# A change to a kernel

A Trainium2 kernel in raw Bass for eight cores. Each change is traced through the code before it is run; then its result is given, and at the end why.

## The inputs

The reference program's inputs, by name, type and shape, before any split over the cores:

~~~text
L0_attn_x: float32 [8, 2048, 2048]
L0_attn_Wi: float32 [128, 2048]
L0_attn_Wo: float32 [2048, 128]
L0_attn_A_log: float32 [128, 16]
L0_attn_Wb: float32 [16, 128]
L0_attn_Wc: float32 [16, 128]
L0_attn_Wdt: float32 [128, 128]
L0_attn_b_dt: float32 [128]
L0_attn_Wg: float32 [128, 2048]
L0_ffn_w_norm: float32 [2048]
L0_ffn_w_gv: float32 [16384, 2048]
L0_ffn_w_out: float32 [2048, 8192]
~~~

## The kernel

This version passes the check below. Parts that the changes do not touch are left out, as marked.

~~~python
import contextlib
import itertools
import numpy as np
import concourse.bass as bass
import concourse.mybir as mybir
from concourse.bass_utils import run_bass_kernel_spmd
F32 = mybir.dt.float32
BF16 = mybir.dt.bfloat16
FP8 = mybir.dt.float8e4
FP16 = mybir.dt.float16
ALU = mybir.AluOpType
AF = mybir.ActivationFunctionType
AX = mybir.AxisListType
S = 2048
D = 2048
NSC = 128
KST = 16
H = 8192
TS = 512
NTS = S // TS
DC = D // 128
HC = H // 128
NT = S // 128
# ... lines 24 to 30 stand in the diff
NU = 2
NQS = 10
NW = 3
NSET = 2 * HC
GATE, VAL = 1, 0
PB, PD, PC, PA = range(4)
CH = (("P1", PA, "A11", "B11", True), ("P7", PD, "S3", "T3", True),
      ("P2", PB, "A12", "B21", True), ("P6", PA, "S2", "T2", False),
      ("P4", PD, "A22", "T4", False), ("P3", PC, "S4", "B22", True),
      ("P5", PA, "S1", "T1", False))
OX = (("P1", PA, "A11", "B11"), ("P7", PD, "S3", "T3"), ("P2", PB, "A12", "B21"),
      ("P4", PD, "A22", "T4"), ("P6", PA, "S2", "T2"), ("P3", PC, "S4", "B22"),
      ("P5", PA, "S1", "T1"))
FOLD = ((PA, 0, 0), (PD, 3, 1), (PB, 0, 2), (PD, 2, 3), (PA, 2, 4), (PC, 1, 5), (PA, 1, 6),
        (PA, 3, 6))
FOLD_PREV = {2: 0, 4: 3, 6: 5, 7: 1}
FOLD_END = (2, 4, 6, 7)
UOP = ("A11", "A21", "S3", "A12", "A22", "S1", "S2", "S4")
URUN = {"A11": 0, "S3": 1, "A12": 2, "A22": 3, "S2": 4, "S4": 5, "S1": 6}
WROW = {"B11": 0, "B22": 1, "B21": 2, "B12": 3, "T1": 4, "T2": 5, "T4": 6, "T3": 7}
NRUN = 32
NPAIR = 16
NUS = 11
AOP = {"A11": 0, "A12": 1, "A22": 2, "S1": 3, "S2": 4, "S3": 5, "S4": 6}
SUM, SSQ, MU, MU2, VAR, SD, RS, V1, V2, SD2, RI, GM, HM, RH, SR, SUMB = range(16)
def n_sign(jp, h, i):
    p = (0, 2, 1, 3)[i] if jp == 0 else i
    return 4 * (2 * jp + (h == VAL)) + p + 1
def n_wsum(jp, h, name):
    return 4 * (2 * jp + (h == VAL)) + {"S3": 1, "S1": 2, "S2": 3, "S4": 4}[name]
def n_prod(n, name):
    order = ("P1", "P2", "P7", "P6", "P4", "P3", "P5") if n == 0 else tuple(c[0] for c in CH)
    return 7 * n + order.index(name) + 1
def n_snap(n, name):
    return 4 * n + ("p1", "p7", "u2", "u4").index(name) + 1
def n_gate(n, v):
    return 2 * (n // 2) + v + 1
def front_loads():
    seq = [("wi",), ("wg",)] + [("xq", 0, c) for c in range(4)] + [("wo",)]
    g = [0]
    def act(n=1):
        for _ in range(n):
            if g[0] < 2 * HC - 2:
                seq.append(("act", g[0]))
                g[0] += 1
    def dve(keep=False):
        if g[0] < 2 * HC - (0 if keep else 2):
            seq.append(("keep" if keep else "dve", g[0]))
            g[0] += 1
    act(2)
    for t in range(NSTEP + 22):
        q, k = divmod(t, KST)
        if t < NSTEP and q + 1 < NTS and k in (1, 3, 5, 7):
            seq.append(("xq", q + 1, (k - 1) // 2))
        act(2 if t < NSTEP and t % 4 == 3 else 1)
        if t >= NSTEP + 8:
            dve()
    for _ in range(NTS):
        dve()
        act()
    while g[0] < 2 * HC - 2:
        act()
        dve()
    dve(True)
    dve(True)
    return seq
ABS_SETS = 44
def out_jobs(n):
    if n == ABS_SETS - 2:
        return 2 * HC - 6 * (ABS_SETS // 2 - 1)
    if n % 2:
        return 1 if n < ABS_SETS - 2 or n in (61, 77, 93, 109, 117) else 0
    if n >= NSET - 2:
        return 0
    return 5 if n < ABS_SETS else 3
WPASS = [int(c) for c in "00101010101010010101010101010111"]
def wpair(M):
    p = WPASS[M]
    return p, WPASS[:M].count(p)
def has_base(i):
# ... lines 111 to 134 left out
    return plan
UNIT_RUNS = [0, 0, 0, 3, 3, 3, 2, 3, 3, 2, 3, 3, 2, 3, 2]
def unit_range(r):
    a = sum(UNIT_RUNS[:r])
    return range(a, a + (UNIT_RUNS[r] if r < len(UNIT_RUNS) else 0))
def opair(G):
    return G if G < 8 else (G - 9) % 8
def n_om(r, x):
    return 7 * r + x + 1
def n_cb(r, k):
    return 8 * r + k + 1
def ulist(m):
    G, l = divmod(m, 8)
    return 2 * opair(G) + (l // 2) % 2, 4 * (G // 8) + 2 * (l // 4) + l % 2
def ustage(m):
    return m if m < 5 else (m - 5) % 3
def uturn(m):
    return 1 if m < 5 else (m - 5) // 3 + 1 + (ustage(m) < 3)
def n_ra(m):
    return m // 2 + 1
def n_rd(m):
    return (m + 1) // 2
def wslot(dp, x):
    return (0, 1, 2, 4, 5, 6, 3)[x] if dp == 0 else 7 + x
def half_loads():
    seq, o = [], 0
    for n in range(NSET):
        jp, s = divmod(n, 4)
        if n == 0:
            seq += [("gv", 0, VAL, i) for i in (0, 2, 1, 3)]
        if s in (1, 3) and jp + 1 < HC // 2:
            seq += [("gv", jp + 1, GATE if s == 1 else VAL, i) for i in range(4)]
        for i in range(out_jobs(n)):
            seq.append(("out", o))
            o += 1
    return seq
G_TILES = [(j, h) for j in range(2, HC) for h in (1, 0)] + [(0, 0), (1, 0), (0, 1), (1, 1)]
def build_program():
    nc = bass.Bass("TRN2", target_bir_lowering=False)
    st = contextlib.ExitStack()
    def din(name, shape):
        return nc.dram_tensor(name, shape, F32, kind="ExternalInput").ap()
    xq = din("xq", [NTS, 4, 128, 4 * TS])
    xn = din("xn", [NT, 128, D])
    wiT = din("wiT", [128, DC * NSC])
    wgT = din("wgT", [128, DC * NSC])
    wdtT = din("wdtT", [NSC, NSC])
    wbT = din("wbT", [NSC, KST])
    wcT = din("wcT", [NSC, KST])
    woT = din("woT", [NSC, D])
    alog = din("alog", [NSC, KST])
    bdt = din("bdt", [NSC, 1])
    wnrep = din("wnrep", [1, D])
    wgvt = din("wgvt", [HC, 2, 128, DC * 128])
    woutT = din("woutT", [HC, 128, D])
    out = nc.dram_tensor("out", [NT, 128, D], F32, kind="ExternalOutput").ap()
    u_sp = nc.dram_tensor("u_sp", [NT, HC // 2, 128, 256], F32, kind="Internal").ap()
    y_sp = nc.dram_tensor("y_sp", [NSC, S], F32, kind="Internal").ap()
    wo_sp = nc.dram_tensor("wo_sp", [NSC, D], BF16, kind="Internal").ap()
    qo_sp = nc.dram_tensor("qo_sp", [2, 8, 2, 128, 16, 256], BF16, kind="Internal").ap()
    r_sp = nc.dram_tensor("r_sp", [8, 2, 128, 4 * TS], F32, kind="Internal").ap()
    def sb(stack, name, shape, dt, side="left"):
        return stack.enter_context(nc.sbuf_tensor(name, shape, dt, side=side))
    def ps(stack, name, shape, dt=F32):
        return stack.enter_context(nc.psum_tensor(name, shape, dt))
    onesf = sb(st, "onesf", [128, 128], F32)
    identf = sb(st, "identf", [128, 128], F32)
    identb = sb(st, "identb", [128, 128], BF16)
    magn = sb(st, "magn", [128, 1], F32)
    magp = sb(st, "magp", [128, 1], F32)
    epsc = sb(st, "epsc", [128, 1], F32)
    nega = sb(st, "nega", [NSC, KST], F32)
    bdt_s = sb(st, "bdt_s", [NSC, 1], F32)
    accg = sb(st, "accg", [128, 2 * HC], F32)
    acco = sb(st, "acco", [128, 2 * HC], F32)
    red2 = sb(st, "red2", [128, 2], F32)
    wsc = sb(st, "wsc", [128, 8], F32)
    st1 = sb(st, "st1", [128, 16 * NT], F32)
    hcl = sb(st, "hcl", [128, NT], F32)
    c1c = sb(st, "c1c", [128, NT], F32)
# ... lines 215 to 223 stand in the diff
    wi_s = sb(sB, "wi_s", [128, DC * NSC], BF16, "right")
    wg_s = sb(sB, "wg_s", [128, DC * NSC], BF16, "right")
    wdt_s = sb(sB, "wdt_s", [NSC, NSC], BF16, "right")
    wdt_f = sb(sB, "wdt_f", [NSC, NSC], F32, "right")
    wbc_f = sb(sB, "wbc_f", [NSC, 2 * KST], F32, "right")
    wbc_b = sb(sB, "wbc_b", [NSC, 2 * KST], BF16, "right")
    alog_s = sb(sB, "alog_s", [NSC, KST], F32, "right")
    carry = sb(sB, "carry", [NSC, KST], F32, "right")
    zbf = sb(sB, "zbf", [NSC, 2 * TS], BF16, "right")
    gsil = sb(sB, "gsil", [NSC, 2 * TS], F32, "right")
    dt_s = sb(sB, "dt_s", [NSC, 2 * TS], F32, "right")
    w_s = sb(sB, "w_s", [NSC, 2 * TS], F32, "right")
    sp2 = sb(sB, "sp2", [NSC, TS], F32, "right")
    ak = sb(sB, "ak", [NSC, 3 * TS], F32, "right")
    uk = sb(sB, "uk", [NSC, 2 * TS], F32, "right")
    stk = sb(sB, "stk", [NSC, 2 * TS], F32, "right")
    pk = sb(sB, "pk", [NSC, 2 * TS], F32, "right")
    yf = sb(sB, "yf", [NSC, TS], F32, "right")
# ... lines 242 to 248 stand in the diff
    c1b = sb(sQ, "c1b", [128, S], F32, "right")
    sA.close()
    Tb = sb(sQ, "Tb", [128, 3 * 8 * TS], FP16, "right")
    sA = contextlib.ExitStack()
    dg = sb(sA, "dg", [128, 2 * TS], F32)
    sA.close()
    sR.close()
    sF = contextlib.ExitStack()
    wop = sb(sF, "wop", [128, NW * 7 * 1024], FP8)
    wa21 = sb(sF, "wa21", [128, 1024], FP8)
    sn = sb(sF, "sn", [128, 4 * TS], F32)
    sg = sb(sF, "sg", [128, 4 * TS], F32)
    Mx = sb(sF, "Mx", [128, S], F32)
    ub = sb(sF, "ub", [128, NU * 2 * TS], F32)
    qs = sb(sF, "qs", [128, NQS * 1024], FP8)
    sF.close()
    s2 = contextlib.ExitStack()
    lt1 = sb(s2, "lt1", [128, 4 * TS], F32)
    wqF = sb(s2, "wqF", [128, 6 * 16 * TS], FP8)
    lt0 = sb(s2, "lt0", [128, 4 * TS], F32)
    s2.close()
    sQ.close()
    pA = contextlib.ExitStack()
    pz = ps(pA, "pz", [NSC, TS])
    pg = ps(pA, "pg", [NSC, TS])
    pb = ps(pA, "pb", [NSC, TS])
    pc = ps(pA, "pc", [NSC, TS])
    py = ps(pA, "py", [NSC, TS])
    pwo = ps(pA, "pwo", [128, 2 * TS])
    ptr = ps(pA, "ptr", [128, D // 2], BF16)
    pA.close()
    pF = contextlib.ExitStack()
    pvg = ps(pF, "pvg", [128, 8 * TS])
    pF.close()
    def sem(name):
        return st.enter_context(nc.semaphore(name))
    s_small, s_wn, s_ysp, s_y0 = sem("small"), sem("wn"), sem("ysp"), sem("y0")
    s_const, s_vconst, s_wdt, s_nega0, s_nega = (sem(n) for n in (
        "const", "vconst", "wdt", "nega0", "nega"))
    rfull = [sem(f"rfull{i}") for i in range(RING)]
    rfree = [sem(f"rfree{i}") for i in range(RING)]
    xfull = [sem(f"xfull{i}") for i in range(NX)]
    s_zg, s_zb, s_gs, s_dtm, s_ln, s_dt, s_w = (sem(n) for n in (
        "zg", "zb", "gs", "dtm", "ln", "dt", "w"))
    s_ak, s_uk, s_st, s_p, s_pb, s_pc, s_yacc, s_cy = (sem(n) for n in (
        "ak", "uk", "st", "p", "pb", "pc", "yacc", "cy"))
    s_yf, s_ybf, s_pwo, s_add, s_sq, s_var, s_v2, s_rt, s_rnd, s_qb, s_ptr, s_q1 = (
        sem(n) for n in ("yf", "ybf", "pwo", "add", "sq", "var", "v2", "rt", "rnd", "qb", "ptr",
                         "q1"))
    s_T, s_dg, s_cm, s_c1, s_red, s_tot, s_mean = (sem(n) for n in (
        "T", "dg", "cm", "c1", "red", "tot", "mean"))
    s_act, s_dve, s_pool = sem("act"), sem("dve"), sem("pool")
    hfull = [sem(f"hfull{i}") for i in range(NHALF)]
    s_ts, s_tsd, s_sign, s_wsum, s_oabs, s_qo, s_so = (sem(n) for n in (
        "ts", "tsd", "sign", "wsum", "oabs", "qo", "so"))
    ufree = [sem(f"us{i}") for i in range(NU)]
    ofree = [sem(f"os{i}") for i in range(NQS)]
    s_tw, s_wnp, s_wnc = sem("tw"), sem("wnp"), sem("wnc")
    s_pr, s_sn, s_x, s_yc, s_g, s_silu, s_u, s_ua, s_mx0, s_mx = (sem(n) for n in (
        "pr", "sn", "x", "yc", "g", "silu", "u", "ua", "mx0", "mx"))
    s_ored, s_otot, s_ord = sem("ored"), sem("otot"), sem("ord")
    wfull = [sem(f"wf{i}") for i in range(14)]
    ust = [sem(f"ust{i}") for i in range(5)]
    ltin = [sem(f"lnt{i}") for i in range(2)]
    rin = [sem(f"rin{i}") for i in range(3)]
    rout = [sem(f"rout{i}") for i in range(2)]
    outd = [sem(f"out{i}") for i in range(3)]
    uin = [sem(f"uin{i}") for i in range(2)]
    uout = [sem(f"uout{i}") for i in range(2)]
    s_y0b, s_wo2, s_om, s_cb, s_yl, s_mu, s_q2d, s_us, s_tu, s_sq2, s_xl, s_last = (sem(n) for n in (
        "y0b", "wo2", "om", "cb", "yl", "mu", "q2d", "us", "tu", "sq2", "xl", "last"))
# ... lines 320 to 326 stand in the diff
    R0 = -(len(FL) - 2) % RING
    def rslot(m):
        return (R0 + m) % RING
    def rturn(m):
        return (m - (rslot(m) - R0) % RING) // RING + 1
    HL = half_loads()
    HM_ = {what: m for m, what in enumerate(HL)}
    def hslot(m):
        return (4 + m) % NHALF
    def hturn(m):
        return (m - (hslot(m) - 4) % NHALF) // NHALF + 1
    def hap(m):
        return ring[:, hslot(m) * 1024:(hslot(m) + 1) * 1024]
    def col(kind, i, n=1):
        return st1[:, kind * NT + i:kind * NT + i + n]
    def half(buf, q):
        return buf[:, (q % 2) * TS:(q % 2 + 1) * TS]
    def akb(t):
        return ak[:, (t % 3) * TS:(t % 3 + 1) * TS]
    def rs(i):
        return res[:, (i % NX) * D:(i % NX + 1) * D]
    def qbi(i):
        return qb[:, (i % 2) * D:(i % 2 + 1) * D]
    xbf = q1[:].bitcast(BF16)
    def xb(q, c):
        return xbf[:, (q * DC + 4 * c) * TS:(q * DC + 4 * c + 4) * TS]
    T_OF = (Ta, Tb)
    def bop(p, name):
        B = lambda kh, q: q1[:, ((2 * p + q) * DC + 8 * kh) * TS:
                             ((2 * p + q) * DC + 8 * kh + 8) * TS]
        if name[0] == "T" and name != "T4":
            i = int(name[1]) - 1
            return T_OF[p][:, i * 8 * TS:(i + 1) * 8 * TS]
        return {"B11": B(0, 0), "B12": B(0, 1), "T4": B(0, 1), "B21": B(1, 0),
                "B22": B(1, 1)}[name]
    def n_T(p, name):
        return 4 * p + {"T3": 1, "T1": 2, "T2": 3, "T4": 4}[name]
    def aop(jp, h, name):
        c = ((2 * jp + (h == VAL)) % NW * 7 + AOP[name]) * 1024
        return wop[:, c:c + 1024]
    def wsrc(jp, h, i):
        return wgvt[2 * jp + i // 2, h][:, (i % 2) * 1024:(i % 2 + 1) * 1024]
    def osrc(i):
        return woutT[i // 2][:, (i % 2) * 1024:(i % 2 + 1) * 1024]
    def tsrc(i):
        (p, c), k = wpair(i // 4), i % 4
        h = k in (1, 3)
        return woutT[32 * p + c + (16 if k in (1, 2) else 0)][:, h * 1024:(h + 1) * 1024]
    def qsl(i):
        return qs[:, (i % NQS) * 1024:(i % NQS + 1) * 1024]
    def n_wfree(jp, h):
        if h == GATE:
            return n_prod(4 * (jp - 2) + 3, "P5") if jp >= 2 else 0
        return n_prod(4 * (jp - 1) + 2, "P5") if jp >= 1 else 0
    def bank(h, b):
        c = ((0 if h == GATE else 4) + b) * TS
        return pvg[:, c:c + TS]
    def bank2(h, b):
        c = ((0 if h == GATE else 4) + b) * TS
        return pvg[:, c:c + 2 * TS]
    def snap_of(i):
        return sn[:, i * TS:(i + 1) * TS]
    def two(buf, v):
        return buf[:, 2 * v * TS:(2 * v + 2) * TS]
    def ubm(m):
        return ub[:, (m % NU) * 2 * TS:(m % NU + 1) * 2 * TS]
    def four(ap):
        return ap.rearrange("p (j t w) -> p j t w", j=2, t=4)
    def quarter(n, v):
        return 2 * ((n // 2) % 2) + v
    s2b = c1b
    yr, wo2 = ring[:, 3072:4096].bitcast(BF16), ring[:, 4096:5120].bitcast(BF16)
    lt2 = ring[:, 3072:5120]
    ta32 = Ta[:, 0:4 * D].bitcast(F32)
    dg2 = ta32[:, D:2 * D]
    wst = Ta[:, 6144:8192].bitcast(FP8)
    q18 = q1[:].bitcast(FP8)
    uslots = [Ta[:, 8192:10240], Ta[:, 10240:12288], Tb[:, 8192:10240], Tb[:, 10240:12288],
              Tb[:, 4096:6144], Tb[:, 6144:8192], Tb[:, 0:2048], Tb[:, 2048:4096],
              Ta[:, 0:2048], Ta[:, 4096:6144], Ta[:, 2048:4096]]
    def uop(G, name):
        return uslots[(8 * G + UOP.index(name)) % NUS]
    def wop2(i):
        o, i = (q18, i) if i < 8 else (wqF, i - 8)
        return o[:, i * 8192:(i + 1) * 8192]
    def stc(m):
        k = ustage(m)
        return ring[:, k * 1024:(k + 1) * 1024] if k < 3 else q1[
            :, 12288 + (k - 3) * 2048:12288 + (k - 2) * 2048].bitcast(F32)
    def lts(r):
        return ((lt0[:], lt1[:])[r % 2] if r < 16 else (lt0[:], lt1[:], lt2)[(r - 16) % 3])
    def ltb(r, b):
        return lts(r)[:, b * TS:(b + 1) * TS]
    def obank(r, b):
        return bank(GATE if r % 2 == 0 else VAL, b)
    def rbank(k, b):
        return bank(GATE, ((PB, PD), (PB, PC))[k][b])
    def unit_bank(t):
        return wst[:, (t % 2) * 2048:(t % 2 + 1) * 2048]
    def n_us(G, name):
        return 4 * G + {"S3": 1, "S1": 2, "S2": 3, "S4": 4}[name]
    def round_wait(e, m):
        e.wait_ge(s_q2, n_ra(m))
        if m >= 1:
            e.wait_ge(s_q2d, n_rd(m))
    def slot_wait(e, G, k):
        idx = 8 * G + k
        if idx >= NUS:
            g, name = (idx - NUS) // 8, UOP[(idx - NUS) % 8]
            if name == "A21":
                e.wait_ge(s_us, 4 * g + 2)
            else:
                e.wait_ge(s_om, n_om(2 * g + 1, URUN[name]))
        elif idx < 2:
            e.wait_ge(s_pr, n_prod(NSET - 3, "P5"))
        elif idx < 8:
            e.wait_ge(s_pr, n_prod(NSET - 1, ("P7", "P6", "P5")[idx // 2 - 1]))
        elif idx == 9:
            e.wait_ge(s_rows, 4)
        else:
            e.wait_ge(s_yr, 1 if idx == 8 else 2)
    def wn_bank(c):
        return (pwo[:, 0:TS], pwo[:, TS:2 * TS], pb[:], pc[:])[c]
    def tile_step(t):
        now = divmod(t - 16, 8) if 16 <= t < 16 + NT * 4 else (None, None)
        old = divmod(t - 24, 8) if t >= 24 and (t - 24) % 8 < 6 and (t - 24) // 8 < NT // 2 else (
            None, None)
        return now, old
    LASTS = NSTEP + 22
    def sp_program(e):
        src = {"wi": lambda w: wiT, "wg": lambda w: wgT, "wo": lambda w: woT,
               "xq": lambda w: xq[w[1], w[2]]}
        for m, what in enumerate(FL):
            if rturn(m) > 1:
                e.wait_ge(rfree[rslot(m)], rturn(m) - 1)
# ... lines 462 to 470 stand in the diff
            half_free(e, HL[m])
        for i in range(NU):
            e.wait_ge(ufree[i], 16 * sum(m % NU == i for m in range(HC)))
        for m in range(3):
            load_u(e, m)
        e.dma_start(out=wo2, in_=wo_sp).then_inc(s_wo2, 16)
        for i in range(118, 128):
            e.wait_ge(ofree[i % NQS], 16 * n_all(i))
        load_x(e, 0)
        e.wait_ge(s_pr, n_prod(NSET - 3, "P5"))
        load_w(e, 0, 0, 0)
        e.dma_start(out=ta32[:, 0:1024], in_=y_sp[:, 0:1024]).then_inc(s_y0, 16)
        load_w(e, 0, 0, 1)
        for m in (3, 4):
            load_u(e, m)
        load_w(e, 0, 0, 2)
        e.dma_start(out=ta32[:, 1024:2048], in_=y_sp[:, 1024:2048]).then_inc(s_y0b, 16)
        e.wait_ge(s_pr, n_prod(NSET - 1, "P1"))
        load_w(e, 0, 0, 3)
        e.wait_ge(s_pr, n_prod(NSET - 1, "P2"))
        load_w(e, 0, 0, 4)
        for m in range(5, 8):
            load_u(e, m)
        e.wait_ge(s_pr, n_prod(NSET - 1, "P4"))
        load_w(e, 0, 0, 5)
        round_wait(e, 4)
        load_w(e, 0, 0, 6)
        e.wait_ge(s_pr, n_prod(NSET - 1, "P3"))
        load_w(e, 0, 1, 0)
        e.wait_ge(s_pr, n_prod(NSET - 1, "P5"))
        load_x(e, 1)
        load_w(e, 0, 1, 1)
        e.wait_ge(s_x, NSET)
        e.wait_ge(s_yc, NSET)
        load_w(e, 0, 1, 2)
        load_u(e, 8)
        e.wait_ge(s_mx, NSET)
        load_w(e, 0, 1, 3)
        load_u(e, 9)
        e.wait_ge(s_tr2, 2)
        load_w(e, 0, 1, 4)
        e.wait_ge(s_ua, NSET)
        for i in range(NU):
            e.wait_ge(ufree[i], 16 * sum(m % NU == i for m in range(NSET)))
        load_w(e, 0, 1, 5)
        load_w(e, 0, 1, 6)
        load_u(e, 10)
        for m in (11, 12):
            load_u(e, m)
        load_x(e, 2)
        for m in range(13, 19):
            load_u(e, m)
        load_u(e, 19)
        load_x(e, 3)
        for m in range(20, 23):
            load_u(e, m)
        for r in range(3, 14):
            load_u(e, 4 * r + 11)
            load_u(e, 4 * r + 12)
            load_x(e, r + 1)
            load_u(e, 4 * r + 13)
            load_u(e, 4 * r + 14)
        load_u(e, 67)
        w_again(e, 14, 0)
        load_u(e, 68)
        w_again(e, 14, 1)
        load_x(e, 15)
        w_again(e, 14, 2)
        load_u(e, 69)
        w_again(e, 14, 3)
        load_u(e, 70)
        w_again(e, 14, 4)
        w_again(e, 14, 5)
        load_u(e, 71)
        w_again(e, 14, 6)
        load_u(e, 72)
        w_again(e, 15, 0)
        load_u(e, 73)
        w_again(e, 15, 1)
        load_u(e, 74)
# ... lines 551 to 620 left out
    def pe_program(e):
        def zg_mm(q, c):
            m = FM[("xq", q, c)]
            e.wait_ge(rfree[rslot(m)], rturn(m))
            if c == 0:
                if q == 0:
                    e.wait_ge(rfree[rslot(1)], rturn(1))
# ... lines 628 to 646 left out
        def wo_mm(i, h):
# ... lines 648 to 650 left out
            if i == 0 and h == 0:
                m = FM[("wo",)]
                e.wait_ge(rfree[rslot(m)], rturn(m))
# ... lines 654 to 660 left out
        def trans(i, h):
# ... lines 662 to 665 left out
            for k in range(8):
                r = e.transpose(ptr[:, k * 128:(k + 1) * 128],
                                qbi(i)[:, (8 * h + k) * 128:(8 * h + k + 1) * 128], identb[:])
            r.then_inc(s_ptr, 1)
# ... lines 670 to 683 left out
        for t in range(LASTS):
# ... lines 685 to 701 left out
            (g, s), (go, so) = tile_step(t)
# ... lines 703 to 712 left out
            if go is not None:
                a, b = 2 * go, 2 * go + 1
                if 1 <= so < 5:
                    trans(*((a, 0), (a, 1), (b, 0), (b, 1))[so - 1])
# ... lines 717 to 858 left out
    def dve_program(e):
# ... lines 860 to 868 left out
        def cast(what, o):
            m = FM[what]
            e.wait_ge(rfull[rslot(m)], 16 * rturn(m))
            e.tensor_copy(out=o, in_=rap[rslot(m)]).then_inc(rfree[rslot(m)], 1)
        def abs_tile(kind):
# ... lines 874 to 878 left out
            e.wait_ge(rfull[rslot(m)], 16 * rturn(m))
            r = e.tensor_reduce(out=accg[:, i:i + 1], in_=rap[rslot(m)], axis=AX.X, op=ALU.add,
                                apply_absolute_value=True)
            if kind == "dve":
                r.then_inc(rfree[rslot(m)], 1)
            else:
                keep_n.append(mark(r))
        g_order = [(m, w[1]) for m, w in enumerate(FL) if w[0] in ("dve", "keep")]
# ... lines 887 to 943 left out
        def add_res(i, h):
            r = rs(i)[:, h * 1024:(h + 1) * 1024]
# ... lines 946 to 950 left out
        def mean(i0):
# ... lines 952 to 954 left out
            done(e.tensor_scalar_mul(out=c(MU), in0=c(SUM), scalar1=1.0 / D))
            done(e.tensor_mul(out=c(MU2), in0=c(MU), in1=c(MU)))
        def stats(i0):
            c = lambda k: col(k, i0, 2)
            e.wait_ge(s_sq, i0 + 2)
            e.scalar_tensor_tensor(out=c(VAR), in0=c(SSQ), scalar=1.0 / D, in1=c(MU2),
# ... lines 961 to 968 left out
        def g_of(i):
            if i == 0:
                e.wait_ge(s_wnc, 4)
            e.wait_ge(s_sq, i + 1)
            done(e.scalar_tensor_tensor(out=rs(i), in0=rs(i), scalar=col(MU, i), in1=wnb[:],
                                        op0=ALU.subtract, op1=ALU.mult))
            g_marks[i] = mark(e.tensor_reduce(out=col(GM, i), in_=rs(i), axis=AX.X, op=ALU.max,
# ... lines 976 to 987 left out
        def round_up(i):
            e.tensor_scalar(out=rs(i), in0=rs(i), scalar1=col(SR, i), scalar2=MAGIC, op0=ALU.mult,
# ... lines 990 to 1007 left out
        for t in range(LASTS):
# ... lines 1009 to 1013 left out
            (g, s), (go, so) = tile_step(t)
# ... lines 1015 to 1035 left out
            if go is not None and so == 0:
                round_up(2 * go + 1)
# ... lines 1038 to 1066 left out
        last_act = max(m for m, w in enumerate(FL) if w[0] == "act")
        e.wait_ge(rfree[rslot(last_act)], rturn(last_act))
# ... lines 1069 to 1071 left out
        done(e.tensor_scalar(out=wsc[:, 0:1], in0=pwo[:, 0:1], scalar1=1.0 / (2 * H * D),
# ... lines 1073 to 1136 left out
        def mean_out():
            e.wait_ge(s_otot, 1)
            e.tensor_scalar(out=wsc[:, 3:4], in0=bank(GATE, PC)[:, 0:1], scalar1=1.0 / (H * D),
# ... lines 1140 to 1259 left out
        def ln_stats(G):
# ... lines 1261 to 1266 left out
            done(e.tensor_scalar_mul(out=c(MU), in0=c(SUM), scalar1=1.0 / D))
# ... lines 1268 to 1272 left out
            e.scalar_tensor_tensor(out=c(VAR), in0=c(SSQ), scalar=1.0 / D, in1=c(MU2),
# ... lines 1274 to 1284 left out
        for i in (0, 2):
            a = ring[:, i * 1024:(i + 1) * 1024]
# ... lines 1287 to 1414 left out
            fold(r, 0)
            if ahead:
                mul(m + 2)
            if r >= 18 and r % 2 == 0:
                ln_stats(G - 1)
            fold(r, 1)
            for t in itertools.islice(todo, 1):
                unit(t)
            if r >= 18 and r % 2 == 0:
                ln_out(G - 1)
            fold(r, 2)
            if ahead:
                mul(m + 3)
                round_here(m + 3)
            fold(r, 3)
            for t in itertools.islice(todo, 1):
                unit(t)
            if ahead and r % 2:
                usum(G + 1, "S1")
                usum(G + 1, "S2")
            elif ahead:
                usum(G + 1, "S3")
            fold(r, 4)
            if ahead and r % 2:
                usum(G + 1, "S4")
            fold(r, 5)
            for t in todo:
                unit(t)
            fold(r, 6)
            if r >= 16:
                fold(r, 7)
        ln_stats(NPAIR - 1)
        ln_out(NPAIR - 1)
    def act_program(e):
        n_chain = [0]
        def done(r):
            n_chain[0] += 1
            r.then_inc(s_act, 1)
            e.wait_ge(s_act, n_chain[0])
        g_order = [(m, w[1]) for m, w in enumerate(FL) if w[0] == "act"]
        g_next = [0]
        def abs_tile(n=1):
            for _ in range(n):
                if g_next[0] >= len(g_order):
                    return
                m, i = g_order[g_next[0]]
                g_next[0] += 1
                e.wait_ge(rfull[rslot(m)], 16 * rturn(m))
                e.activation(out=rap[rslot(m)], in_=rap[rslot(m)], func=AF.Abs,
                             accum_out=accg[:, i:i + 1]).then_inc(rfree[rslot(m)], 1)
        def xload(i):
            if i < NT:
                e.dma_start(out=rs(i), in_=xn[i]).then_inc(xfull[i % NX], 16)
        def zg_out(q):
            e.wait_ge(s_zg, q + 1)
            if q >= 2:
                e.wait_ge(s_pc, 16 * (q - 1))
            e.copy(out=half(zbf, q), in_=pz[:]).then_inc(s_zb, 1)
            if q >= 2:
                e.wait_ge(s_yf, q - 1)
            e.activation(out=half(gsil, q), in_=pg[:], func=AF.Silu).then_inc(s_gs, 1)
        def softplus(q):
            d = half(dt_s, q)
            e.wait_ge(s_dtm, q + 1)
            if q == 0:
                e.wait_ge(s_small, 80)
            if q >= 2:
                e.wait_ge(s_ak, 16 * (q - 1))
            e.activation(out=d, in_=pg[:], func=AF.Relu, bias=bdt_s[:])
            if q >= 1:
                e.wait_ge(s_dt, q)
            done(e.activation(out=sp2[:], in_=pg[:], func=AF.Abs, bias=bdt_s[:]))
            r = e.activation(out=sp2[:], in_=sp2[:], func=AF.Exp, scale=-1.0)
            if q == 0:
                n_chain[0] += 1
                r.then_inc(s_act, 1)
                e.activation(out=nega[:], in_=alog_s[:], func=AF.Exp).then_inc(s_nega0, 1)
                e.wait_ge(s_act, n_chain[0])
            else:
                done(r)
# ... lines 1495 to 1503 stand in the diff
            e.wait_ge(s_v2 if k else s_var, i0 // 2 + 1)
            if i0 == 0 and k == 0:
                e.wait_ge(s_vconst, 4)
            e.activation(out=c(SD2 if k else SD), in_=c(V2 if k else VAR), func=AF.Sqrt,
                         bias=epsc[:]).then_inc(s_rt, 1)
        def round_down(i):
            e.wait_ge(s_rnd, i + 1)
            if i >= 2:
                e.wait_ge(s_ptr, 2 * (i - 2) + 2)
            e.activation(out=qbi(i), in_=rs(i), func=AF.Identity, bias=magn[:]).then_inc(s_qb, 1)
        def trans_out(i, h):
            ts, c0 = i // 4, (i % 4) * 128
            o = q1[:, (ts * DC + 8 * h) * TS:(ts * DC + 8 * h + 8) * TS].rearrange(
                "p (k w) -> p k w", k=8)[:, :, c0:c0 + 128]
            e.wait_ge(s_ptr, 2 * i + h + 1)
            e.copy(out=o, in_=ptr.ap().rearrange("p (k w) -> p k w", k=8)).then_inc(s_q1, 1)
        for i in range(NX):
            xload(i)
        e.wait_ge(s_wnp, 4)
        for c in range(4):
            e.copy(out=wnb[:, c * TS:(c + 1) * TS], in_=wn_bank(c)).then_inc(s_wnc, 1)
        zg_out(0)
        softplus(0)
        abs_tile(2)
        for t in range(LASTS):
            q, k = divmod(t, KST)
            if t < NSTEP and q + 1 < NTS:
                if k == 10:
# ... lines 1532 to 1548 stand in the diff
                    round_down(a + so)
                    e.wait_ge(s_qb, a + so + 1)
                    xload(a + so + NX)
                else:
                    trans_out(*((a, 0), (a, 1), (b, 0), (b, 1))[so - 2])
        for b in range(NTS):
            abs_tile(1)
            if b == 0:
                e.wait_ge(s_yacc, NSTEP)
                e.wait_ge(s_ysp, 16 * (NTS + 1))
            e.wait_ge(s_cm, b + 1)
            e.copy(out=c1b[:, b * TS:(b + 1) * TS], in_=(pb, pc)[b % 2][:]).then_inc(s_c1, 1)
        while g_next[0] < len(g_order):
            abs_tile(1)
        e.wait_ge(s_mean, 1)
        def sign(jp, h, i, a):
            o = aop(jp, h, ("A11", "A12", None, "A22")[i]) if i != 2 else wa21[:]
            if i == 2 and (jp, h) != (0, GATE):
                e.wait_ge(s_wsum, n_wsum(jp, h, "S1") - 4)
            if i == 0 and n_wfree(jp, h):
                e.wait_ge(s_pr, n_wfree(jp, h))
            e.activation(out=o, in_=a, func=AF.Sign, bias=magn[:], saturate=False).then_inc(
                s_sign, 1)
        n_scaled = [2]
        def tern(jp, h, i):
            n_scaled[0] += 1
            e.wait_ge(s_ts, n_scaled[0])
            sign(jp, h, i, hap(HM_[("gv", jp, h, i)]))
        def abs_out(i):
            m = HM_[("out", i)]
            e.wait_ge(hfull[hslot(m)], 16 * hturn(m))
            e.activation(out=hap(m), in_=hap(m), func=AF.Abs,
                         accum_out=acco[:, i:i + 1]).then_inc(s_oabs, 1)
        def store_base(i):
            (p, c), k = wpair(i // 4), i % 4
            e.wait_ge(s_qo, i + 1)
            e.dma_start(out=qo_sp[p, k, :, :, c, :].rearrange("d p w -> p d w"),
                        in_=qsl(i).bitcast(BF16).rearrange("p (d w) -> p d w", d=2)).then_inc(
                            ofree[i % NQS], 16)
        def store_sums(M):
            z = wpair(M)[1]
            for n, k in enumerate((0, 3, 1, 2)):
                i = 4 * M + k
                e.wait_ge(s_tw, 4 * z + n + 1)
                e.dma_start(out=qo_sp[0, 4 + k, :, :, z, :].rearrange("d p w -> p d w"),
                            in_=qsl(i).bitcast(BF16).rearrange("p (d w) -> p d w", d=2)).then_inc(
                                ofree[i % NQS], 16)
        def tern_out(i):
            m = HM_[("out", 2 * HC + i)]
            e.wait_ge(hfull[hslot(m)], 16 * hturn(m))
            if i == 0:
                e.wait_ge(s_so, 1)
            r = e.activation(out=hap(m), in_=hap(m), func=AF.Identity, scale=wsc[:, 4:5],
                             bias=magp[:])
            n_chain[0] += 1
            r.then_inc(s_act, 1)
            if i >= 1 and has_base(i - 1):
                store_base(i - 1)
            if i >= 9 and (i - 9) % 4 == 0 and WPASS[(i - 9) // 4] == 0:
                store_sums((i - 9) // 4)
            e.wait_ge(s_act, n_chain[0])
            if i >= NQS:
                e.wait_ge(ofree[i % NQS], 16 * n_before(i))
            e.activation(out=qsl(i), in_=hap(m), func=AF.Sign, bias=magn[:],
                         saturate=False).then_inc(s_qo, 1)
        SN = {"p1": (0, "P1", PA), "u2": (1, "P6", PA), "u4": (2, "P5", PA), "p7": (3, "P7", PD)}
        def snap(n, name):
            i, prod, b = SN[name]
            e.wait_ge(s_pr, n_prod(n, prod))
            if n >= 1:
                e.wait_ge(s_x if i < 2 else s_yc, n)
            e.copy(out=snap_of(i), in_=bank(1 - n % 2, b)).then_inc(s_sn, 1)
        def through(n, v):
            h, m, q = 1 - n % 2, 2 * (n // 2) + v, quarter(n, v)
            if h == GATE:
                e.wait_ge(s_g, n_gate(n, v))
                e.activation(out=two(sg, v), in_=two(sg, v), func=AF.Silu).then_inc(s_silu, 1)
            else:
                e.wait_ge(s_u, m + 1)
                e.dma_start(out=u_sp[4 * q:4 * q + 4, n // 4].rearrange("t p w -> p t w"),
# ... lines 1629 to 1647 left out
        for x, i in enumerate((0, 2, 1, 3)):
# ... lines 1649 to 1652 left out
            sign(0, GATE, i, ring[:, i * 1024:(i + 1) * 1024])
# ... lines 1654 to 1697 left out
        def squares(r, k):
# ... lines 1699 to 1707 left out
            e.activation(out=wst[:, 0:1024].bitcast(BF16), in_=ltb(r, blk), func=AF.Square,
# ... lines 1709 to 1751 left out
    def pool_program(e):
# ... lines 1753 to 1763 left out
        e.wait_ge(rfree[rslot(m)], rturn(m))
# ... lines 1765 to 1777 left out
        for t in range(LASTS):
            q, k = divmod(t, KST)
            if t < NSTEP and q + 1 < NTS and k in (1, 3, 5, 7):
                c = (k - 1) // 2
                m = FM[("xq", q + 1, c)]
                e.wait_ge(rfull[rslot(m)], 16 * rturn(m))
                e.tensor_copy(out=xb(q + 1, c), in_=rap[rslot(m)]).then_inc(rfree[rslot(m)], 1)
# ... lines 1785 to 1797 left out
        for i in (1, 3):
            scale(ring[:, i * 1024:(i + 1) * 1024])
# ... lines 1800 to 1845 left out
    st.close()
    return nc
def kernel(L0_attn_x, L0_attn_Wi, L0_attn_Wo, L0_attn_A_log, L0_attn_Wb,
# ... lines 1849 to 1856 left out
    shared = {
# ... lines 1858 to 1860 left out
        "wnrep": f(a(L0_ffn_w_norm).reshape(1, D)),
        "wgvt": f(W4.transpose(1, 0, 4, 3, 2).reshape(HC, 2, 128, DC * 128)),
        "woutT": f(a(L0_ffn_w_out).T.reshape(HC, 128, D)),
# ... lines 1864 to 1866 left out
    for b in range(B):
# ... lines 1868 to 1870 left out
        m["xn"] = f(x[b]).reshape(NT, 128, D)
        in_maps.append(m)
    res = run_bass_kernel_spmd(nc, in_maps, core_ids=list(range(B)))
    out = np.empty((B, S, D), np.float32)
    for b in range(B):
        out[b] = np.asarray(res.results[b]["out"]).reshape(S, D)
    return out
~~~

## The check

Each version is built for the chip and then run in the instruction-level simulator with its race detector on. The run must end, and the outputs must be finite and agree with the reference within bounds. A version can fail by a data race, a semaphore race, a deadlock, NaN or inf, wrong values, a read of memory that it has not written, or a refusal by the build. The simulator fills memory that was never written with NaN and refuses most reads of bytes that still belong to an earlier tile.

## Change 1, to the kernel above

~~~diff
--- before.py
+++ after.py
@@ -24,7 +24,7 @@
 EPS = 1e-5
 QB = 127.0
 MAGIC = 12582912.0
-RING = 4
+RING = 5
 NX = 4
 NSTEP = NTS * KST
 NHALF = 5
@@ -215,9 +215,12 @@
     c2c = sb(st, "c2c", [128, NT], F32)
     sQ = contextlib.ExitStack()
     q1 = sb(sQ, "q1", [128, NTS * DC * TS], FP16)
+    sW = contextlib.ExitStack()
+    ringw = sb(sW, "ringw", [128, RING * 2048], F32)
+    sW.close()
     ring = sb(sQ, "ring", [128, NHALF * 1024], F32)
     sR = contextlib.ExitStack()
-    ringb = sb(sR, "ringb", [128, 2 * 2048], F32)
+    ringb = sb(sR, "ringb", [128, RING * 2048 - NHALF * 1024], F32)
     sA = contextlib.ExitStack()
     sB = contextlib.ExitStack()
     wo_s = sb(sA, "wo_s", [NSC, D], BF16)
@@ -242,7 +245,6 @@
     ybf = sb(sA, "ybf", [NSC, 2 * TS], BF16)
     res = sb(sA, "res", [128, NX * D], F32)
     qb = sb(sA, "qb", [128, 2 * D], BF16)
-    sqj = sb(sA, "sqj", [128, D], BF16)
     wnb = sb(sA, "wnb", [128, D], F32)
     sB.close()
     Ta = sb(sQ, "Ta", [128, 3 * 8 * TS], FP16, "right")
@@ -320,7 +322,8 @@
     s_tr2, s_red2, s_dgs, s_rows, s_s2b, s_yr = (sem(n) for n in (
         "tr2", "red2", "dgs", "rows", "s2b", "yr"))
     s_q2, s_var2, s_sd2, s_fin = (sem(n) for n in ("q2", "var2", "sd2", "fin"))
-    rap = [ring[:, 0:2048], ring[:, 2048:4096], ringb[:, 0:2048], ringb[:, 2048:4096]]
+    rap = [ring[:, 0:2048], ring[:, 2048:4096], ringw[:, 4096:6144], ringb[:, 1024:3072],
+           ringb[:, 3072:5120]]
     FL = front_loads()
     FM = {what[:2] if what[0] in ("act", "dve", "keep") else what: m
           for m, what in enumerate(FL)}
@@ -462,9 +465,12 @@
             e.dma_start(out=rap[rslot(m)], in_=src[what[0]](what) if what[0] in src
                         else wgvt[G_TILES[what[1]]]).then_inc(rfull[rslot(m)], 16)
         for m, what in enumerate(HL):
-            if 1 <= m <= 4:
+            if m == 0:
+                k = max(k for k in range(len(FL)) if rslot(k) == 2)
+                e.wait_ge(rfree[2], rturn(k))
+            elif m <= 4:
                 e.wait_ge(s_sign, n_sign(0, GATE, hslot(m)))
-            elif m > 4:
+            else:
                 half_free(e, HL[m - NHALF])
             half_load(e, m, what)
         for m in range(len(HL) - NHALF, len(HL)):
@@ -1495,9 +1501,9 @@
             e.activation(out=sp2[:], in_=sp2[:], func=AF.Ln, bias=1.0).then_inc(s_ln, 1)
         def square(i):
             e.wait_ge(s_add, 2 * i + 2)
-            if i >= 1:
-                e.wait_ge(s_sq, i)
-            e.activation(out=sqj[:], in_=rs(i), func=AF.Square,
+            if i >= 2:
+                e.wait_ge(s_ptr, 2 * (i - 2) + 2)
+            e.activation(out=qbi(i), in_=rs(i), func=AF.Square,
                          accum_out=col(SSQ, i)).then_inc(s_sq, 1)
         def root(i0, k):
             c = lambda kind: col(kind, i0, 2)
@@ -1532,17 +1538,17 @@
                     zg_out(q + 1)
                 elif k == 11:
                     softplus(q + 1)
+            (g, s), (go, so) = tile_step(t)
+            if s == 3:
+                square(2 * g)
+            elif s == 5:
+                square(2 * g + 1)
             abs_tile(2 if t < NSTEP and t % 4 == 3 else 1)
-            (g, s), (go, so) = tile_step(t)
             if g is not None:
                 if s == 6:
                     root(2 * g, 0)
                 elif s == 7:
                     root(2 * g, 1)
-                elif s == 2:
-                    square(2 * g)
-                elif s == 4:
-                    square(2 * g + 1)
             if go is not None:
                 a, b = 2 * go, 2 * go + 1
                 if so < 2:
~~~

### Trace

1. Hunks in order.
- `RING = 5`: alters `rslot`, `rturn`, `R0`, and the lengths of `rfull` and `rfree`.
- Buffers: `ringw` (10240 F32 columns) is opened and closed before `ring`; `ringb` grows from 4096 to 5120 columns.
- `sqj` is removed from `sA`.
- `rap` becomes five slots; slot 2 is `ringw[:, 4096:6144]`.
- SP: half-load 0 gains a wait on `rfree[2]`.
- `square` writes `qbi(i)`; its `s_sq` wait is replaced by one on `s_ptr`.
- ACT loop: squares move from s = 2, 4 to s = 3, 5, ahead of `abs_tile`.

2. Does the slot map tile memory correctly? `ringw` starts after `q1`, is closed, and `ring` (5120 columns) takes the same base, followed by `ringb`. In `ringw` columns, slots 0 and 1 are 0–4095, slot 2 is 4096–6143, slot 3 is `ringb` 1024–3071 = 6144–8191, and slot 4 is 8192–10239. They are disjoint and end at 10240. Slot 2 is loaded and read through the same `rap[2]`, so no consumer meets another name's bytes.

3. Is the turn arithmetic right at 5? `R0 = -(len(FL) - 2) % RING` puts load len-2 in slot 0 and len-1 in slot 1. Both are "keep" loads, so `ring[:, 0:4096]` still holds what `sign(0, GATE, i, ring[...])` reads. Going back, len-3 is slot 4, len-4 slot 3, len-5 slot 2. `rturn` counts from the first load of each slot, and each reload waits for `rturn(m) - 1` frees. One load per slot is outstanding, so no two increments can satisfy one wait wrongly.

4. Half slot 4 is `ring[:, 4096:5120]`, now the first half of front slot 2. Can half-load 0 (`hslot(0)` = 4) land too early? The new wait takes the greatest k with `rslot(k) == 2`, which is len-5, and waits for its turn. That load is a "dve" tile, whose `tensor_reduce` ends in `then_inc(rfree[...], 1)`. Keeps never increment, but they sit in slots 0 and 1. The wait is reachable and covers the last reader. Half-loads 1 to 4 still wait on `n_sign`, and later ones on `half_free`.

5. Space, in bytes per partition, at the front peak.
- `q1` 65536; `ring` plus `ringb` 20480 + 20480 = 40960.
- `sA`: `wo_s` 4096, `ybf` 2048, `res` 32768, `qb` 8192, `wnb` 8192, giving 55296.
- `sB`: 46144.
- Persistent small buffers: about 3640 before padding.

The sum is 211576 against about 208 KiB usable (the Trainium skill's SBUF page: 224 KiB less 16 KiB of scratch). The ring gained 4096 and `sqj` gave up 4096, so the peak is unchanged. The later stage with `dg`, `Ta`, `c1b` and `Tb` is about 172 KB.

6. Which aliases move? `wnb` stays, while `wo_s`, `ybf`, `res` and `qb` shift up 4096. Three overlaps deserve a look.

`Tb` starts 57344 below the right end, near byte 155648. `qb` now ends near 157240, so about 1.6 KB of `qbi(1)`'s upper half lies under the start of `Tb`, where `sqj` used to lie. Can T1 of p = 1 be written while `trans(15, 1)` still reads? `n_T` orders T3 before T1. By the usual T3 = B22 − B12, T3 consumes the h = 1 columns, which `trans_out(15, 1)` writes after waiting `s_ptr` ≥ 32, after the last transpose. The T lines themselves are left out, so this order is inferred from the names and counts.

`dg` sat on `wo_s` and still does exactly. It now also lies under the end of `wop`, `wa21` and the start of `sn`. ACT writes `wa21` and `sn` after its four `c1b` copies, each behind `s_cm`, by which time PE has read `dg`.

`wop` now covers slots 2 to 4 of the front ring. Its first writes follow `e.wait_ge(s_mean, 1)`, and that mean needs every absolute sum, so the ring reads are over. `Mx`, `ub` and `qs` fall on `res` and `qb`, whose last ACT accesses and transposes precede the `trans_out` waits in ACT's own stream.

7. `square(i)` into `qb`. Shape: `qbi(i)` is [128, 2048] BF16, matching `rs(i)`, in SBUF, which ACT may write. For i = 0, 1 the buffers are fresh. For i = 2 it waits `s_ptr` ≥ 2, both transposes of tile 0; for i = 9, ≥ 16, tile 7; for i = 15, ≥ 28, tile 13. So the previous occupant has been read.

Next, `round_down(i)` overwrites `qbi(i)`: is it ordered after `square(i)`? `g_of(i)` waits `s_sq` ≥ i + 1, `round_up(i)` scales that result, and `round_down` waits `s_rnd` ≥ i + 1. Transposes read rounded values, since `s_qb` is incremented only by `round_down`. The lost `s_sq` wait protected one shared `sqj`; consecutive tiles now use different halves.

8. Deadlock by the new `s_ptr` wait? Take g = 1: square(2) runs at t = 27, where go = 0, so = 3, and wants `trans(0, 1)`. PE issues that at so = 2. Its PSUM buffer `ptr` needs `trans_out(0, 0)`, which ACT does at so = 2, t = 26, earlier. Square(3) runs at t = 29, so = 5, and wants `trans(1, 1)`, issued at so = 4 after ACT's `trans_out(1, 0)` at so = 4. With squares left at s = 2 and 4, the wait would have preceded the `trans_out` it needs, so the move fits. At g = 7, square(14) is t = 75 and square(15) t = 77, with go = 6. The pattern repeats.

9. Could DVE, stalled on `s_sq`, hold up PE or a load? `mean(i0)` works on pairs and `root` comes at s = 6, so `stats` and `g_of` seemingly fall late in the group; those lines are left out. The load for an ACT tile of step t-1 reuses the slot five entries earlier, a DVE tile of about t-4 in the alternating tail, already consumed. Placed before `abs_tile`, the squares do not stand behind their own step's ACT tile, and the deeper ring gives more slack.

10. Values: `accum_out=col(SSQ, i)`, its input and its function are unchanged, and the BF16 result was scratch before and is scratch now. Sums cannot differ.

11. Weighing: no printed line produces a fault. The riskiest new access is the square's write over `qbi(i)`, closed by `e.wait_ge(s_ptr, 2 * (i - 2) + 2)`; the new half-slot overlap is closed by `e.wait_ge(rfree[2], rturn(k))`. Remaining doubt lies in the unprinted T and DVE step lines: a race through the moved `Tb` overlap, or a stall, would be the likeliest miss. The forecast is a pass.

Verdict before the run: it passes the check (chance of passing: 84 in 100).

### Result

The version passed the check. It also gave the right result on a Trainium2 chip.

## Why change 1 passed

A near version failed with a data race:

~~~text
RaceCondition: Single-core race (core 0)
WRITE(ring) without proper synchronization with prior op WRITE(ringw) that updates rfull2 to 464, but this WRITE only waited on rfull2 >= 448. Both are SDMA packets (numbered per (queue, engine) ring, over the whole run, in the order their producers registered them): prior is packets on HWDGE queue of SP (qSPDynamicHW) engines 0,1,2,3,4,5,6,7,8,9,10,11,12,13,14,15 (#142 on engine 0); current is packets on HWDGE queue of SP (qSPDynamicHW) engines 0,1,2,3,4,5,6,7,8,9,10,11,12,13,14,15 (#147 on engine 0): same ring (engine 0), but no packet from #142 up to (not including) #147 carries DMB or WB,  [cut]
[cut]
~~~

From that version to this one:

~~~diff
--- before.py
+++ after.py
@@ -323,5 +323,6 @@
         "tr2", "red2", "dgs", "rows", "s2b", "yr"))
     s_q2, s_var2, s_sd2, s_fin = (sem(n) for n in ("q2", "var2", "sd2", "fin"))
-    rap = [ringw[:, i * 2048:(i + 1) * 2048] for i in range(RING)]
+    rap = [ring[:, 0:2048], ring[:, 2048:4096], ringw[:, 4096:6144], ringb[:, 1024:3072],
+           ringb[:, 3072:5120]]
     FL = front_loads()
     FM = {what[:2] if what[0] in ("act", "dve", "keep") else what: m
@@ -465,7 +466,10 @@
                         else wgvt[G_TILES[what[1]]]).then_inc(rfull[rslot(m)], 16)
         for m, what in enumerate(HL):
-            if 1 <= m <= 4:
+            if m == 0:
+                k = max(k for k in range(len(FL)) if rslot(k) == 2)
+                e.wait_ge(rfree[2], rturn(k))
+            elif m <= 4:
                 e.wait_ge(s_sign, n_sign(0, GATE, hslot(m)))
-            elif m > 4:
+            else:
                 half_free(e, HL[m - NHALF])
             half_load(e, m, what)
~~~

It holds because the first half-load is held until slot 2 is free. `hslot(0)` is 4, so that load writes `ring[:, 4096:5120]`, the same bytes as the first half of front slot 2, `ringw[:, 4096:6144]`. Under `RING = 4` no `rap` slot reached those columns of `ring`, so separate memory protected half-load 0 and it needed no wait.

Recounting `front_loads()` gives 147 entries, so the last entry in slot 2 is number 142 (from 0), and `rturn` is 29. Its completion raises `rfull2` to 16 × 29 = 464.

The near version had no wait for m == 0. The message says that the WRITE(ring) waited only on `rfull2 >= 448`, which is turn 28, and it numbers the packets #142 and #147. Only load 142 raises `rfull2` to 464, and SP issues half-load 0 directly after its 147 front loads, so these are the last slot-2 load and half-load 0. Both were on the same SP ring. The DMA page says that data descriptors carry no barrier, so ring order does not order two writes.

`e.wait_ge(rfree[2], rturn(k))` closes it: the consumer waits `rfull` for 464, uses the tile, and only then increments `rfree[2]` to 29.

The new `rap` list leaves slot 2 on `ringw` and its bytes unchanged, so it does not close this race. The new `rap` list without the wait was not run.

The trace in hindsight. The forecast was right, and step 4 decided it. Step 4 is false in one point: "That load is a "dve" tile, whose `tensor_reduce` ends in `then_inc(rfree[...], 1)`". The list ends in four (dve, act) pairs and two keeps, so len-5 is an "act" tile. Its reader is ACT's in-place `activation`, which also ends in `then_inc(rfree[rslot(m)], 1)`, so the conclusion stands. Step 6 is also loose where it says that `wop` covers slots 2 to 4: `wop` starts where `ringb` did, at column 5120 of the front ring, so it covers only the second half of slot 2.

Step 6 inferred the T order from names and counts. Step 9 guessed at the DVE step order, with `mean`, `stats` and the tile calls partly left out. The result settles that neither doubt failed in the simulator. The right result on the chip is separate evidence and proves no order there.

To carry over. When a ring grows over bytes that a later phase's buffer reuses, find the last earlier load of each overlapped slot and check that the later phase's first write waits for that load's consumer. Two DMA writes to the same bytes on one queue are not ordered by issue.
